# A change to a kernel

A Trainium2 kernel in Tile for eight cores. Each change is traced through the code before it is run; then its result is given, and at the end why.

## The inputs

From the reference program:

~~~python
kernel_name = 'mk_perceiver_d1_seqx_r2_82fbac'
~~~

The reference program's inputs, by name, type and shape, before any split over the cores:

~~~text
x: bfloat16 [4, 128, 512]
ctx_1024: bfloat16 [4, 2048, 512]
L0_xattn_cos: bfloat16 [2048, 32]
L0_xattn_sin: bfloat16 [2048, 32]
L0_xattn_ln_lat_g: bfloat16 [512]
L0_xattn_ln_lat_b: bfloat16 [512]
L0_xattn_ln_ctx_g: bfloat16 [512]
L0_xattn_ln_ctx_b: bfloat16 [512]
L0_xattn_Wq: bfloat16 [512, 1024]
L0_xattn_Wkv: bfloat16 [512, 2048]
L0_xattn_Wo: bfloat16 [1024, 512]
L0_xattn_bo: bfloat16 [512]
L0_attn_qkv_w: bfloat16 [512, 1536]
L0_attn_qkv_b: bfloat16 [1536]
L0_attn_proj_w: bfloat16 [512, 512]
L0_attn_proj_b: bfloat16 [512]
L0_ffn_router_w: bfloat16 [512, 8]
L0_ffn_sg: bfloat16 [512, 512]
L0_ffn_su: bfloat16 [512, 512]
L0_ffn_sd: bfloat16 [512, 512]
L0_ffn_wg: bfloat16 [8, 512, 512]
L0_ffn_wu: bfloat16 [8, 512, 512]
L0_ffn_wd: bfloat16 [8, 512, 512]
~~~

## The kernel

This version passes the check below.

~~~python
from concourse import bass, mybir
from concourse.libnrt import (
    PhysicalAddress,
    get_dma_mask_from_physical,
    logical_to_physical_core_id,
)
from concourse.kernels.custom_comms.operand import DstId, remote_transfer
from concourse.masks import make_identity
BF = mybir.dt.bfloat16
F32 = mybir.dt.float32
HF = mybir.dt.float16
ALU = mybir.AluOpType
AF = mybir.ActivationFunctionType
AX = mybir.AxisListType
ENG = mybir.EngineType
GROUPS = [list(range(8))]
AB = ("core_a", "core_b")
def input_shard_spec():
    return {
        "x": (AB, None, None),
        "ctx_1024": (AB, "hbm", None),
        "L0_xattn_cos": ("hbm", None),
        "L0_xattn_sin": ("hbm", None),
        "L0_ffn_sg": (None, "hbm"),
        "L0_ffn_su": (None, "hbm"),
        "L0_ffn_sd": ("hbm", None),
        "L0_ffn_wg": ("hbm", None, None),
        "L0_ffn_wu": ("hbm", None, None),
        "L0_ffn_wd": ("hbm", None, None),
    }
def _dst(arm, rank):
    logical = arm.logical - arm.logical % 8 + rank
    phys = logical_to_physical_core_id(logical, arm.node_id_4, trn_type="TRN2")
    pa = PhysicalAddress.from_phys(phys, node_id=arm.node_id_4)
    mask = get_dma_mask_from_physical(arm.pa.phys, phys)
    return DstId(rid=pa.rid, pnc=pa.pnc), mask
def kernel(tc, ins, outs):
    nc = tc.nc
    NH, NG, HG = 16, 4, 4
    SW = 272
    from contextlib import ExitStack
    with ExitStack() as es:
        P = es.enter_context(tc.sbuf_pool(name="const", bufs=1))
        W = es.enter_context(tc.sbuf_pool(name="work", bufs=2))
        PS = es.enter_context(tc.psum_pool(name="ps", bufs=2))
        def mm_tile(shape, dt=F32, name="mm"):
            return PS.tile(shape, dt, tag="mm", name=name, bufs=2)
        x_sb = P.tile([128, 512], BF, name="x_sb")
        ctx_sb = []
        csn = P.tile([128, 2, 8, 32], BF, name="csn")
        vecs = P.tile([16, 128], BF, name="vecs")
        rw = P.tile([128, 4, 8], BF, name="rw")
        sgu = P.tile([128, 4, 2, 256], BF, name="sgu")
        sdw = P.tile([128, 2, 512], BF, name="sdw")
        def w4(name, src):
            t = W.tile([128, 4, 512], BF, tag="w4", name=name, bufs=14)
            nc.sync.dma_start(out=t[:], in_=src)
            return t
        bo_bc = P.tile([128, 512], BF, name="bo_bc")
        brow = P.tile([1, 2048], BF, name="brow")
        ctx_v = ins["ctx_1024"][:, :, :].rearrange("o (p t) c -> p (o t) c", p=128)
        kv_v = ins["L0_xattn_Wkv"][:, :].rearrange("(k p) n -> p k n", p=128)
        dma = nc.sync.dma_start
        dma(out=x_sb[:], in_=ins["x"][0, :, :])
        for i in range(4):
            ct = W.tile([128, 2, 512], BF, tag="p2", name="ct", bufs=12)
            dma(out=ct[:], in_=ctx_v[:, 2 * i : 2 * i + 2, :])
            ctx_sb += [ct[:, 0, :], ct[:, 1, :]]
        for i, n in enumerate(("L0_xattn_ln_lat_g", "L0_xattn_ln_lat_b", "L0_xattn_ln_ctx_g", "L0_xattn_ln_ctx_b")):
            nc.scalar.dma_start(out=vecs[4 * i : 4 * i + 4, :], in_=ins[n][:].rearrange("(k p) -> k p", k=4))
        nc.scalar.dma_start(out=csn[:, 0], in_=ins["L0_xattn_cos"][:, :].rearrange("(p t) j -> p t j", p=128))
        nc.scalar.dma_start(out=csn[:, 1], in_=ins["L0_xattn_sin"][:, :].rearrange("(p t) j -> p t j", p=128))
        kpn = "(k p) n -> p k n"
        wq_v = ins["L0_xattn_Wq"][:, :].rearrange(kpn, p=128)
        wo_v = ins["L0_xattn_Wo"][:, :].rearrange(kpn, p=128)
        qkv_v = ins["L0_attn_qkv_w"][:, :].rearrange(kpn, p=128)
        wk, wq, wv, wo = [None] * 2, [None] * 2, [None] * 2, [None] * 2
        wk[0] = w4("wk0", kv_v[:, :, 0:512])
        wq[0] = w4("wq0", wq_v[:, :, 0:512])
        wq[1] = w4("wq1", wq_v[:, :, 512:1024])
        wk[1] = w4("wk1", kv_v[:, :, 512:1024])
        wv[0] = w4("wv0", kv_v[:, :, 1024:1536])
        wv[1] = w4("wv1", kv_v[:, :, 1536:2048])
        dma(out=bo_bc[:], in_=ins["L0_xattn_bo"][:].unsqueeze(0).to_broadcast([128, 512]))
        wo[0] = w4("wo0", wo_v[:, 0:4, :])
        wo[1] = w4("wo1", wo_v[:, 4:8, :])
        dma(out=brow[:, 0:1536], in_=ins["L0_attn_qkv_b"][:].unsqueeze(0))
        dma(out=brow[:, 1536:2048], in_=ins["L0_attn_proj_b"][:].unsqueeze(0))
        wqkv = [w4(f"wqkv{i}", qkv_v[:, :, 512 * i : 512 * i + 512]) for i in range(3)]
        wp = w4("wp", ins["L0_attn_proj_w"][:, :].rearrange(kpn, p=128))
        dma(out=rw[:], in_=ins["L0_ffn_router_w"][:, :].rearrange(kpn, p=128))
        dma(out=sgu[:, :, 0, :], in_=ins["L0_ffn_sg"][:, :].rearrange(kpn, p=128))
        dma(out=sgu[:, :, 1, :], in_=ins["L0_ffn_su"][:, :].rearrange(kpn, p=128))
        dma(out=sdw[:], in_=ins["L0_ffn_sd"][:, :].rearrange(kpn, p=128))
        wg, wu, wd = [], [], []
        for e in range(4):
            wg.append(w4(f"wg{e}", ins["L0_ffn_wg"][e, :, :].rearrange(kpn, p=128)))
            wu.append(w4(f"wu{e}", ins["L0_ffn_wu"][e, :, :].rearrange(kpn, p=128)))
            wd.append(w4(f"wd{e}", ins["L0_ffn_wd"][e, :, :].rearrange(kpn, p=128)))
        ident = P.tile([128, 128], BF, name="ident")
        make_identity(nc, ident[:])
        identh = P.tile([128, 128], HF, name="identh")
        nc.gpsimd.tensor_copy(out=identh[:], in_=ident[:])
        eps = P.tile([128, 1], F32, name="eps")
        nc.vector.memset(eps[:], 1e-5)
        m11 = P.tile([128, 1], F32, name="m11")
        nc.vector.memset(m11[:], -11.0)
        ones = P.tile([1, 128], BF, name="ones")
        nc.vector.memset(ones[:], 1.0)
        perm = P.tile([128, 128], HF, name="perm")
        for h in (0, 64):
            nc.gpsimd.tensor_copy(out=perm[:, h : h + 32], in_=ident[:, h + 32 : h + 64])
            nc.gpsimd.tensor_scalar(out=perm[:, h + 32 : h + 64], in0=ident[:, h : h + 32], scalar1=-1.0, scalar2=0.0, op0=ALU.mult, op1=ALU.add)
        bmask = P.tile([128, 128], BF, name="bmask")
        nc.gpsimd.memset(bmask[:], 0.0)
        for h in range(4):
            nc.gpsimd.memset(bmask[32 * h : 32 * h + 32, 32 * h : 32 * h + 32], 1.0)
        vt = P.tile([128, 8, NH, 65], HF, name="vt")
        nc.gpsimd.memset(vt[:, :, :, 64:65], 1.0)
        gath = P.tile([128, 8, 512], BF, name="gath")
        nc.gpsimd.memset(gath[:], 0.0)
        both = [P.tile([128, 2, SW // 2], F32, name=f"both{g}") for g in range(NG)]
        def rstd_of(var_ap, n, tag):
            std = W.tile([128, n], F32, tag="std" + tag, name="std")
            r = W.tile([128, n], F32, tag="rstd" + tag, name="rstd")
            nc.scalar.activation(out=std[:], in_=var_ap, func=AF.Sqrt, bias=eps[:], scale=1.0)
            nc.vector.reciprocal(out=r[:], in_=std[:])
            return r
        def layernorm(dst, src, tag):
            st = W.tile([128, 6], F32, tag="st" + tag, name="st")
            mv = W.tile([128, 2], F32, tag="mv" + tag, name="mv")
            nc.vector.bn_stats(out=st[:], in_=src)
            nc.vector.bn_aggr(out=mv[:], in_=st[:])
            r = rstd_of(mv[:, 1:2], 1, tag)
            nc.vector.tensor_scalar(out=dst, in0=src, scalar1=mv[:, 0:1], scalar2=r[:], op0=ALU.subtract, op1=ALU.mult)
        aff = P.tile([128, 16], F32, name="aff")
        pv = mm_tile([128, 16], BF, "pv")
        nc.tensor.transpose(pv[:], vecs[:], ident[0:16, 0:16])
        nc.vector.tensor_copy(out=aff[:], in_=pv[:])
        ctxn = []
        ctxT = P.tile([128, 4, 1024], BF, name="ctxT")
        for half in range(2):
            mvc = W.tile([128, 4, 2], F32, tag="mvc", name="mvc")
            for i in range(4):
                t = 4 * half + i
                st = W.tile([128, 6], F32, tag="stc", name="stc", bufs=4)
                nc.vector.bn_stats(out=st[:], in_=ctx_sb[t])
                nc.vector.bn_aggr(out=mvc[:, i, :], in_=st[:])
            r = rstd_of(mvc[:, :, 1], 4, "c")
            for i in range(4):
                t = 4 * half + i
                if i % 2 == 0:
                    cn = W.tile([128, 2, 512], HF, tag="p2", name="cn", bufs=12)
                    ctxn += [cn[:, 0, :], cn[:, 1, :]]
                nc.vector.tensor_scalar(out=ctxn[t], in0=ctx_sb[t], scalar1=mvc[:, i, 0:1], scalar2=r[:, i : i + 1], op0=ALU.subtract, op1=ALU.mult)
            for k in range(4):
                pt = mm_tile([128, 4, 128], HF, "ptc")
                for i in range(4):
                    nc.tensor.transpose(pt[:, i, :], ctxn[4 * half + i][:, 128 * k : 128 * k + 128], identh[:])
                dst = ctxT[:, k, 512 * half : 512 * half + 512]
                if k % 2 == 0:
                    nc.scalar.activation(out=dst, in_=pt[:].rearrange("p a b -> p (a b)"), func=AF.Identity, bias=aff[:, 12 + k : 13 + k], scale=aff[:, 8 + k : 9 + k])
                else:
                    nc.vector.tensor_scalar(out=dst, in0=pt[:].rearrange("p a b -> p (a b)"), scalar1=aff[:, 8 + k : 9 + k], scalar2=aff[:, 12 + k : 13 + k], op0=ALU.mult, op1=ALU.add)
        trig = P.tile([128, 2, 1024], HF, name="trig")
        for c in range(2):
            rep = W.tile([128, 8, 4, 32], BF, tag="rep", name="rep", bufs=1)
            nc.gpsimd.tensor_copy(out=rep[:], in_=csn[:, c].unsqueeze(2).to_broadcast([128, 8, 4, 32]))
            pt = mm_tile([128, 8, 128], BF, "ptt")
            for t in range(8):
                nc.tensor.transpose(pt[:, t, :], rep[:, t].rearrange("p a b -> p (a b)"), ident[:])
            nc.scalar.copy(out=trig[:, c, :], in_=pt[:].rearrange("p a b -> p (a b)"))
        xn = P.tile([128, 512], F32, name="xn")
        layernorm(xn[:], x_sb[:], "x")
        lat = P.tile([128, 512], HF, name="lat")
        layernorm(lat[:], xn[:], "y")
        latT = P.tile([128, 4, 128], HF, name="latT")
        pt = mm_tile([128, 4, 128], HF, "ptl")
        for k in range(4):
            nc.tensor.transpose(pt[:, k, :], lat[:, 128 * k : 128 * k + 128], identh[:])
        for k in range(4):
            nc.vector.tensor_scalar(out=latT[:, k, :], in0=pt[:, k, :], scalar1=aff[:, k : k + 1], scalar2=aff[:, 4 + k : 5 + k], op0=ALU.mult, op1=ALU.add)
        qT = P.tile([128, 8, 128], HF, name="qT")
        qsT = P.tile([128, 8, 128], HF, name="qsT")
        for jj in range(2):
            pq = mm_tile([128, 4, 128], F32, "pq")
            for j in range(4):
                for k in range(4):
                    nc.tensor.matmul(pq[:, j, :], wq[jj][:, k, 128 * j : 128 * j + 128], latT[:, k, :], start=k == 0, stop=k == 3)
            nc.scalar.mul(out=qT[:, 4 * jj : 4 * jj + 4, :], in_=pq[:], mul=0.125)
            pq2 = mm_tile([128, 4, 128], F32, "pq2")
            nc.tensor.matmul(pq2[:], perm[:], qT[:, 4 * jj : 4 * jj + 4, :], start=True, stop=True)
            nc.scalar.copy(out=qsT[:, 4 * jj : 4 * jj + 4, :], in_=pq2[:])
        xb = P.tile([128, 512], F32, name="xb")
        nc.gpsimd.tensor_tensor(out=xb[:], in0=x_sb[:], in1=bo_bc[:], op=ALU.add)
        negm = [both[g][:, 0, 132:136] for g in range(NG)]
        lsum = [both[g][:, 0, 128:132] for g in range(NG)]
        t1 = [None] * 8
        t2 = [None] * 8
        pT = [None] * NH
        def k_proj(j):
            kj = W.tile([128, 1024], HF, tag="kj", name="kj")
            for c in range(2):
                pk = mm_tile([128, 512], F32, "pk")
                for k in range(4):
                    nc.tensor.matmul(pk[:], wk[j // 4][:, k, 128 * (j % 4) : 128 * (j % 4) + 128], ctxT[:, k, 512 * c : 512 * c + 512], start=k == 0, stop=k == 3)
                nc.scalar.copy(out=kj[:, 512 * c : 512 * c + 512], in_=pk[:])
            t1[j] = W.tile([128, 1024], HF, tag="t1", name="t1")
            t2[j] = W.tile([128, 1024], HF, tag="t2", name="t2")
            nc.vector.tensor_tensor(out=t1[j][:], in0=kj[:], in1=trig[:, 0, :], op=ALU.mult)
            nc.gpsimd.tensor_tensor(out=t2[j][:], in0=kj[:], in1=trig[:, 1, :], op=ALU.mult)
        def v_proj(t):
            for c in range(2):
                pk = mm_tile([128, 512], F32, "pvv")
                for k in range(4):
                    nc.tensor.matmul(pk[:], ctxT[:, k, 128 * t : 128 * t + 128], wv[c][:, k, :], start=k == 0, stop=k == 3)
                nc.scalar.copy(out=vt[:, t, 8 * c : 8 * c + 8, 0:64], in_=pk[:].rearrange("p (h d) -> p h d", h=8))
        def scores(j):
            s = [PS.tile([128, 1024], F32, tag="s", name=f"s{a}", bufs=2) for a in range(2)]
            for c in range(2):
                cs = slice(512 * c, 512 * c + 512)
                for i, (qq, tt) in enumerate(((qT, t1[j]), (qsT, t2[j]))):
                    for a in range(2):
                        pr = slice(64 * a, 64 * a + 64)
                        nc.tensor.matmul(s[a][:, cs], qq[pr, j, :], tt[pr, cs], start=i == 0, stop=i == 1)
            for a in range(2):
                h = 2 * j + a
                g, hl = divmod(h, HG)
                sc = W.tile([128, 1024], F32, tag="sc", name="sc", bufs=2)
                mx = W.tile([128, 1], F32, tag="mx", name="mx", bufs=4)
                nc.vector.tensor_scalar(out=sc[:], in0=s[a][:], scalar1=11.0, scalar2=None, op0=ALU.min, op1=ALU.max, accum_out=mx[:])
                nm = negm[g][:, hl : hl + 1]
                nc.vector.tensor_scalar(out=nm, in0=mx[:], scalar1=-1.0, scalar2=11.0, op0=ALU.mult, op1=ALU.min)
                lo = W.tile([128, 1], F32, tag="lo", name="lo", bufs=4)
                nc.scalar.activation(out=lo[:], in_=nm, func=AF.Exp, bias=m11[:], scale=1.0)
                pr = W.tile([128, 1024], BF, tag="pr", name="pr", bufs=2)
                nc.scalar.activation(out=pr[:], in_=sc[:], func=AF.Exp, bias=nm, scale=1.0)
                pc = W.tile([128, 1024], BF, tag="pc", name="pc", bufs=2)
                nc.vector.tensor_scalar(out=pc[:], in0=pr[:], scalar1=lo[:], scalar2=None, op0=ALU.max)
                pp = PS.tile([128, 8, 128], BF, tag="pt", name="pp", bufs=1)
                for t in range(8):
                    nc.tensor.transpose(pp[:, t, :], pc[:, 128 * t : 128 * t + 128], ident[:])
                pT[h] = W.tile([128, 8, 128], BF, tag="p2", name=f"pT{h}", bufs=12)
                if a == 0:
                    nc.scalar.copy(out=pT[h][:], in_=pp[:])
                else:
                    nc.vector.tensor_copy(out=pT[h][:], in_=pp[:])
        def av(g):
            po = PS.tile([128, HG, 65], F32, tag="o", name="po", bufs=1)
            for hl in range(HG):
                h = g * HG + hl
                for t in range(8):
                    nc.tensor.matmul(po[:, hl, :], pT[h][:, t, :], vt[:, t, h, :], start=t == 0, stop=t == 7)
            nc.vector.tensor_copy(out=lsum[g], in_=po[:, :, 64])
            rl = W.tile([128, HG], F32, tag="rl", name="rl")
            nc.vector.reciprocal(out=rl[:], in_=lsum[g])
            nc.vector.tensor_tensor(
                out=both[g][:].bitcast(HF)[:, 0, 0:256].rearrange("p (h d) -> p h d", h=HG),
                in0=po[:, :, 0:64],
                in1=rl[:].unsqueeze(2).to_broadcast([128, HG, 64]),
                op=ALU.mult,
            )
        for j in range(8):
            k_proj(j)
            if j >= 1:
                scores(j - 1)
            if j < 4:
                v_proj(2 * j)
                v_proj(2 * j + 1)
            if j >= 5:
                av(j - 5)
        scores(7)
        av(3)
        with tc.collective(replica_groups=GROUPS, shared_outs=[b[:, 1, :] for b in both], sems=NG) as cc:
            sems = list(cc.sems)
            for g in range(NG):
                for arm in tc.SwitchCoreId([ENG.Pool], n=128):
                    to, mask = _dst(arm, (arm.logical % 8) ^ 1)
                    cc.remote_dma_fused([
                        remote_transfer(dst_ids=[to], dma_engine_mask=mask, remote_sem=sems[g].sem, src=both[g][:, 0, :], dst=both[g][:, 1, :])
                    ])
                cc.wait_inc(sems[g], 16, acquire=[both[g][:, 1, :]])
        oT = P.tile([128, 8, 128], HF, name="oT")
        for g in range(NG):
            bf32 = both[g]
            ls, nm = bf32[:, :, 128:132], bf32[:, :, 132:136]
            nM = W.tile([128, 4], F32, tag="nM", name="nM")
            nc.vector.tensor_tensor(out=nM[:], in0=nm[:, 0], in1=nm[:, 1], op=ALU.min)
            d = W.tile([128, 2, 4], F32, tag="dd", name="dd")
            nc.vector.tensor_tensor(out=d[:], in0=nM[:].unsqueeze(1).to_broadcast([128, 2, 4]), in1=nm, op=ALU.subtract)
            w = W.tile([128, 2, 4], F32, tag="ww", name="ww")
            nc.scalar.activation(out=w[:], in_=d[:], func=AF.Exp)
            wl = W.tile([128, 2, 4], F32, tag="wl", name="wl")
            nc.vector.tensor_tensor(out=wl[:], in0=w[:], in1=ls, op=ALU.mult)
            L = W.tile([128, 4], F32, tag="L", name="L")
            nc.vector.tensor_tensor(out=L[:], in0=wl[:, 0], in1=wl[:, 1], op=ALU.add)
            rL = W.tile([128, 4], F32, tag="rL", name="rL")
            nc.vector.reciprocal(out=rL[:], in_=L[:])
            al = W.tile([128, 2, 4], F32, tag="al", name="al")
            nc.vector.tensor_tensor(out=al[:], in0=wl[:], in1=rL[:].unsqueeze(1).to_broadcast([128, 2, 4]), op=ALU.mult)
            osc = W.tile([128, 2, 4, 64], HF, tag="osc", name="osc")
            for z in range(2):
                nc.vector.tensor_tensor(
                    out=osc[:, z],
                    in0=both[g][:].bitcast(HF)[:, z, 0:256].rearrange("p (h d) -> p h d", h=4),
                    in1=al[:, z].unsqueeze(2).to_broadcast([128, 4, 64]),
                    op=ALU.mult,
                )
            po = mm_tile([128, 2, 128], F32, "poT")
            for cc2 in range(2):
                for z in range(2):
                    nc.tensor.matmul(po[:, cc2, :], osc[:, z, 2 * cc2 : 2 * cc2 + 2, :].rearrange("p h d -> p (h d)"), identh[:], start=z == 0, stop=z == 1)
            nc.scalar.copy(out=oT[:, 2 * g : 2 * g + 2, :], in_=po[:])
        py = PS.tile([128, 512], F32, tag="s", name="py", bufs=2)
        for k in range(8):
            nc.tensor.matmul(py[:], oT[:, k, :], wo[k // 4][:, k % 4, :], start=k == 0, stop=k == 7)
        x1 = P.tile([128, 512], F32, name="x1")
        nc.vector.tensor_tensor(out=x1[:], in0=py[:], in1=xb[:], op=ALU.add)
        def transposed(src, name):
            ptb = mm_tile([128, 4, 128], HF, "ptb")
            for k in range(4):
                nc.tensor.transpose(ptb[:, k, :], src[:, 128 * k : 128 * k + 128], identh[:])
            dst = P.tile([128, 4, 128], HF, name=name)
            nc.vector.tensor_copy(out=dst[:], in_=ptb[:])
            return dst
        x1n = P.tile([128, 512], HF, name="x1n")
        layernorm(x1n[:], x1[:], "b")
        x1T = transposed(x1n, "x1T")
        def nat_proj(c, tag):
            pz = PS.tile([128, 512], F32, tag=tag, name="pz" + tag, bufs=2)
            nc.tensor.matmul(pz[:], ones[:], brow[:, 512 * c : 512 * c + 512], start=True, stop=False)
            for k in range(4):
                nc.tensor.matmul(pz[:], x1T[:, k, :], wqkv[c][:, k, :], start=False, stop=k == 3)
            return pz
        def inv_norm(pz, tag):
            sq = W.tile([128, 512], F32, tag="sq", name="sq")
            nc.scalar.activation(out=sq[:], in_=pz[:], func=AF.Square)
            ss = W.tile([128, 16], F32, tag="ss" + tag, name="ss")
            nc.vector.reduce_sum(out=ss[:], in_=sq[:].rearrange("p (h d) -> p h d", h=16), axis=AX.X)
            nn = W.tile([128, 16], F32, tag="nn" + tag, name="nn")
            nc.scalar.activation(out=nn[:], in_=ss[:], func=AF.Sqrt)
            nc.vector.tensor_scalar(out=nn[:], in0=nn[:], scalar1=1e-12, scalar2=None, op0=ALU.max)
            rr = W.tile([128, 16], F32, tag="rr" + tag, name="rr")
            nc.vector.reciprocal(out=rr[:], in_=nn[:])
            return rr
        def scaled(pz, rr, name):
            o = P.tile([128, 512], HF, name=name)
            nc.vector.tensor_tensor(
                out=o[:].rearrange("p (h d) -> p h d", h=16),
                in0=pz[:].rearrange("p (h d) -> p h d", h=16),
                in1=rr[:].unsqueeze(2).to_broadcast([128, 16, 32]),
                op=ALU.mult,
            )
            return o
        pk = nat_proj(1, "s")
        rk = inv_norm(pk, "k")
        pq = nat_proj(0, "s")
        rq = inv_norm(pq, "q")
        kn = scaled(pk, rk, "kn")
        qn = scaled(pq, rq, "qn")
        pvv = nat_proj(2, "mm")
        vb = P.tile([128, 512], HF, name="vb")
        nc.scalar.copy(out=vb[:], in_=pvv[:])
        qnT = transposed(qn, "qnT")
        pkv = PS.tile([128, 4, 128], F32, tag="s", name="pkv", bufs=2)
        for g in range(4):
            gs = slice(128 * g, 128 * g + 128)
            nc.tensor.matmul(pkv[:, g, :], kn[:, gs], vb[:, gs], start=True, stop=True)
        kvm = P.tile([128, 4, 128], HF, name="kvm")
        nc.vector.tensor_tensor(out=kvm[:], in0=pkv[:], in1=bmask[:].unsqueeze(1).to_broadcast([128, 4, 128]), op=ALU.mult)
        pa = PS.tile([128, 4, 128], F32, tag="s", name="pa", bufs=2)
        for g in range(4):
            nc.tensor.matmul(pa[:, g, :], kvm[:, g, :], qnT[:, g, :], start=True, stop=True)
        aT = P.tile([128, 4, 128], HF, name="aT")
        nc.scalar.copy(out=aT[:], in_=pa[:])
        p2 = PS.tile([128, 512], F32, tag="s", name="p2", bufs=2)
        nc.tensor.matmul(p2[:], ones[:], brow[:, 1536:2048], start=True, stop=False)
        for g in range(4):
            nc.tensor.matmul(p2[:], aT[:, g, :], wp[:, g, :], start=False, stop=g == 3)
        x2 = P.tile([128, 512], F32, name="x2")
        nc.vector.tensor_tensor(out=x2[:], in0=p2[:], in1=x1[:], op=ALU.add)
        x2n = P.tile([128, 512], HF, name="x2n")
        layernorm(x2n[:], x2[:], "f")
        x2T = transposed(x2n, "x2T")
        plg = PS.tile([128, 8], F32, tag="o", name="plg", bufs=1)
        for k in range(4):
            nc.tensor.matmul(plg[:], x2T[:, k, :], rw[:, k, :], start=k == 0, stop=k == 3)
        lg = P.tile([128, 8], F32, name="lg")
        nc.vector.tensor_copy(out=lg[:], in_=plg[:])
        top = P.tile([128, 8], F32, name="top")
        nc.vector.max(out=top[:], in_=lg[:])
        nmx = P.tile([128, 1], F32, name="nmx")
        nc.vector.tensor_scalar(out=nmx[:], in0=top[:, 0:1], scalar1=-1.0, scalar2=None, op0=ALU.mult)
        ex = P.tile([128, 8], F32, name="ex")
        zz = P.tile([128, 1], F32, name="zz")
        nc.scalar.activation(out=ex[:], in_=lg[:], func=AF.Exp, bias=nmx[:], scale=1.0, accum_out=zz[:])
        cwe = P.tile([128, 8], F32, name="cwe")
        s2 = P.tile([128, 1], F32, name="s2")
        nc.vector.scalar_tensor_tensor(out=cwe[:], in0=lg[:], scalar=top[:, 1:2], in1=ex[:], op0=ALU.is_ge, op1=ALU.mult, accum_out=s2[:])
        den = P.tile([128, 1], F32, name="den")
        nc.vector.tensor_scalar(out=den[:], in0=zz[:], scalar1=1e-9, scalar2=s2[:], op0=ALU.mult, op1=ALU.add)
        rden = P.tile([128, 1], F32, name="rden")
        nc.vector.reciprocal(out=rden[:], in_=den[:])
        cw8 = P.tile([128, 8], F32, name="cw8")
        nc.vector.tensor_scalar(out=cw8[:], in0=cwe[:], scalar1=rden[:], scalar2=None, op0=ALU.mult)
        pid = nc.vector.partition_id()
        cw = P.tile([128, 4], F32, name="cw")
        nc.vector.tensor_copy(out=cw[:], in_=cw8[:, bass.ds((pid % 2) * 4, 4)])
        acc = P.tile([128, 512], F32, name="acc")
        def glu(pg, pu, n, name):
            sl = W.tile([128, n], BF, tag="sl", name="sl")
            nc.scalar.activation(out=sl[:], in_=pg, func=AF.Silu)
            hh = W.tile([128, n], BF, tag="hh", name="hh")
            nc.vector.tensor_tensor(out=hh[:], in0=pu, in1=sl[:], op=ALU.mult)
            return hh
        psh = mm_tile([128, 2, 256], F32, "psh")
        for u in range(2):
            for ft in range(2):
                for k in range(4):
                    nc.tensor.matmul(psh[:, u, 128 * ft : 128 * ft + 128], sgu[:, k, u, 128 * ft : 128 * ft + 128], x2T[:, k, :], start=k == 0, stop=k == 3)
        hs = glu(psh[:, 0, :], psh[:, 1, :], 256, "sh")
        hts = [(hs, None)]
        for e in range(4):
            pg = PS.tile([128, 512], F32, tag="s", name="pg", bufs=2)
            pu = PS.tile([128, 512], F32, tag="mm", name="pu", bufs=2)
            for dst, w in ((pg, wg), (pu, wu)):
                for ft in range(4):
                    for k in range(4):
                        nc.tensor.matmul(dst[:, 128 * ft : 128 * ft + 128], w[e][:, k, 128 * ft : 128 * ft + 128], x2T[:, k, :], start=k == 0, stop=k == 3)
            hh = glu(pg[:], pu[:], 512, f"e{e}")
            if e == 0:
                pd = PS.tile([128, 512], F32, tag="o", name="pds", bufs=1)
                for ft in range(2):
                    nc.tensor.matmul(pd[:], hs[:, 128 * ft : 128 * ft + 128], sdw[:, ft, :], start=ft == 0, stop=ft == 1)
                nc.vector.scalar_tensor_tensor(out=acc[:], in0=x2[:], scalar=0.5, in1=pd[:], op0=ALU.mult, op1=ALU.add)
            pd = PS.tile([128, 512], F32, tag="pt" if e % 2 else "o", name="pd", bufs=1)
            for ft in range(4):
                nc.tensor.matmul(pd[:], hh[:, 128 * ft : 128 * ft + 128], wd[e][:, ft, :], start=ft == 0, stop=ft == 3)
            if e < 3:
                nc.vector.scalar_tensor_tensor(out=acc[:], in0=pd[:], scalar=cw[:, e : e + 1], in1=acc[:], op0=ALU.mult, op1=ALU.add)
            else:
                part = P.tile([128, 512], BF, name="part")
                nc.vector.scalar_tensor_tensor(out=part[:], in0=pd[:], scalar=cw[:, e : e + 1], in1=acc[:], op0=ALU.mult, op1=ALU.add)
        with tc.collective(replica_groups=GROUPS, shared_outs=[gath[:]], sems=1, stream="fin") as cc:
            (arr,) = cc.sems
            for arm in tc.SwitchCoreId([ENG.Pool], n=256):
                r = arm.logical % 8
                to, mask = _dst(arm, 0)
                cc.remote_dma_fused([
                    remote_transfer(dst_ids=[to], dma_engine_mask=mask, remote_sem=arr.sem, src=part[:], dst=gath[:, r, :])
                ])
                if r == 0:
                    cc.wait_inc(arr, 4 * 16 + 4 * 8, acquire=[gath[:]])
        res = W.tile([128, 4, 512], BF, tag="sc", name="res", bufs=2)
        gv = gath[:].rearrange("p (b h) c -> p b h c", h=2)
        for b in range(4):
            nc.vector.tensor_tensor(out=res[:, b, :], in0=gv[:, b, 0, :], in1=gv[:, b, 1, :], op=ALU.add)
            nc.sync.dma_start(out=outs[0][b, :, :], in_=res[:, b, :])
~~~

## The check

Each version is built for the chip and then run in the instruction-level simulator with its race detector on. The run must end, and the outputs must be finite and agree with the reference within bounds. A version can fail by a data race, a semaphore race, a deadlock, NaN or inf, wrong values, a read of memory that it has not written, or a refusal by the build. The simulator fills memory that was never written with NaN and refuses most reads of bytes that still belong to an earlier tile. Tile gives a tile its slot at its first write; tiles of one tag take their slots in the order in which the code first writes them, while other ready work may be reordered; a deadlock over slots is found when the kernel is built.

## Change 1, to the kernel above

~~~diff
--- before.py
+++ after.py
@@ -61,11 +61,12 @@
         ctx_v = ins["ctx_1024"][:, :, :].rearrange("o (p t) c -> p (o t) c", p=128)
         kv_v = ins["L0_xattn_Wkv"][:, :].rearrange("(k p) n -> p k n", p=128)
         dma = nc.sync.dma_start
-        dma(out=x_sb[:], in_=ins["x"][0, :, :])
         for i in range(4):
             ct = W.tile([128, 2, 512], BF, tag="p2", name="ct", bufs=12)
             dma(out=ct[:], in_=ctx_v[:, 2 * i : 2 * i + 2, :])
             ctx_sb += [ct[:, 0, :], ct[:, 1, :]]
+            if i == 1:
+                dma(out=x_sb[:], in_=ins["x"][0, :, :])
         for i, n in enumerate(("L0_xattn_ln_lat_g", "L0_xattn_ln_lat_b", "L0_xattn_ln_ctx_g", "L0_xattn_ln_ctx_b")):
             nc.scalar.dma_start(out=vecs[4 * i : 4 * i + 4, :], in_=ins[n][:].rearrange("(k p) -> k p", k=4))
         nc.scalar.dma_start(out=csn[:, 0], in_=ins["L0_xattn_cos"][:, :].rearrange("(p t) j -> p t j", p=128))
@@ -77,9 +78,9 @@
         wk, wq, wv, wo = [None] * 2, [None] * 2, [None] * 2, [None] * 2
         wk[0] = w4("wk0", kv_v[:, :, 0:512])
         wq[0] = w4("wq0", wq_v[:, :, 0:512])
+        wv[0] = w4("wv0", kv_v[:, :, 1024:1536])
+        wk[1] = w4("wk1", kv_v[:, :, 512:1024])
         wq[1] = w4("wq1", wq_v[:, :, 512:1024])
-        wk[1] = w4("wk1", kv_v[:, :, 512:1024])
-        wv[0] = w4("wv0", kv_v[:, :, 1024:1536])
         wv[1] = w4("wv1", kv_v[:, :, 1536:2048])
         dma(out=bo_bc[:], in_=ins["L0_xattn_bo"][:].unsqueeze(0).to_broadcast([128, 512]))
         wo[0] = w4("wo0", wo_v[:, 0:4, :])
@@ -101,8 +102,6 @@
         make_identity(nc, ident[:])
         identh = P.tile([128, 128], HF, name="identh")
         nc.gpsimd.tensor_copy(out=identh[:], in_=ident[:])
-        eps = P.tile([128, 1], F32, name="eps")
-        nc.vector.memset(eps[:], 1e-5)
         m11 = P.tile([128, 1], F32, name="m11")
         nc.vector.memset(m11[:], -11.0)
         ones = P.tile([1, 128], BF, name="ones")
@@ -117,14 +116,10 @@
             nc.gpsimd.memset(bmask[32 * h : 32 * h + 32, 32 * h : 32 * h + 32], 1.0)
         vt = P.tile([128, 8, NH, 65], HF, name="vt")
         nc.gpsimd.memset(vt[:, :, :, 64:65], 1.0)
-        gath = P.tile([128, 8, 512], BF, name="gath")
-        nc.gpsimd.memset(gath[:], 0.0)
         both = [P.tile([128, 2, SW // 2], F32, name=f"both{g}") for g in range(NG)]
         def rstd_of(var_ap, n, tag):
-            std = W.tile([128, n], F32, tag="std" + tag, name="std")
             r = W.tile([128, n], F32, tag="rstd" + tag, name="rstd")
-            nc.scalar.activation(out=std[:], in_=var_ap, func=AF.Sqrt, bias=eps[:], scale=1.0)
-            nc.vector.reciprocal(out=r[:], in_=std[:])
+            nc.gpsimd.tensor_scalar(out=r[:], in0=var_ap, scalar1=1e-5, scalar2=-0.5, op0=ALU.add, op1=ALU.pow)
             return r
         def layernorm(dst, src, tag):
             st = W.tile([128, 6], F32, tag="st" + tag, name="st")
@@ -137,42 +132,39 @@
         pv = mm_tile([128, 16], BF, "pv")
         nc.tensor.transpose(pv[:], vecs[:], ident[0:16, 0:16])
         nc.vector.tensor_copy(out=aff[:], in_=pv[:])
-        ctxn = []
-        ctxT = P.tile([128, 4, 1024], BF, name="ctxT")
+        ctxT = W.tile([128, 4, 1024], HF, tag="big", name="ctxT", bufs=1)
+        xn = P.tile([128, 512], F32, name="xn")
+        lat = P.tile([128, 512], HF, name="lat")
         for half in range(2):
-            mvc = W.tile([128, 4, 2], F32, tag="mvc", name="mvc")
-            for i in range(4):
-                t = 4 * half + i
-                st = W.tile([128, 6], F32, tag="stc", name="stc", bufs=4)
-                nc.vector.bn_stats(out=st[:], in_=ctx_sb[t])
-                nc.vector.bn_aggr(out=mvc[:, i, :], in_=st[:])
-            r = rstd_of(mvc[:, :, 1], 4, "c")
-            for i in range(4):
-                t = 4 * half + i
-                if i % 2 == 0:
-                    cn = W.tile([128, 2, 512], HF, tag="p2", name="cn", bufs=12)
-                    ctxn += [cn[:, 0, :], cn[:, 1, :]]
-                nc.vector.tensor_scalar(out=ctxn[t], in0=ctx_sb[t], scalar1=mvc[:, i, 0:1], scalar2=r[:, i : i + 1], op0=ALU.subtract, op1=ALU.mult)
+            ptc = [
+                PS.tile([128, 4, 128], HF, tag="s", name="ptc", bufs=2) if k % 2 else mm_tile([128, 4, 128], HF, "ptc")
+                for k in range(4)
+            ]
+            for pr in range(2):
+                mvc = W.tile([128, 2, 2], F32, tag="mvc", name="mvc", bufs=4)
+                ts = [4 * half + 2 * pr, 4 * half + 2 * pr + 1]
+                for i, t in enumerate(ts):
+                    st = W.tile([128, 6], F32, tag="stc", name="stc", bufs=4)
+                    nc.vector.bn_stats(out=st[:], in_=ctx_sb[t])
+                    nc.vector.bn_aggr(out=mvc[:, i, :], in_=st[:])
+                r = rstd_of(mvc[:, :, 1], 2, "c")
+                cn = W.tile([128, 2, 512], HF, tag="p2", name="cn", bufs=12)
+                nc.vector.tensor_scalar(out=cn[:, 0, :], in0=ctx_sb[ts[0]], scalar1=mvc[:, 0, 0:1], scalar2=r[:, 0:1], op0=ALU.subtract, op1=ALU.mult)
+                nmr = W.tile([128, 1], F32, tag="nmr", name="nmr", bufs=4)
+                nc.vector.scalar_tensor_tensor(out=nmr[:], in0=mvc[:, 1, 0:1], scalar=-1.0, in1=r[:, 1:2], op0=ALU.mult, op1=ALU.mult)
+                nc.scalar.activation(out=cn[:, 1, :], in_=ctx_sb[ts[1]], func=AF.Identity, bias=nmr[:], scale=r[:, 1:2])
+                for i, t in enumerate(ts):
+                    for k in range(4):
+                        nc.tensor.transpose(ptc[k][:, t % 4, :], cn[:, i, 128 * k : 128 * k + 128], identh[:])
             for k in range(4):
-                pt = mm_tile([128, 4, 128], HF, "ptc")
-                for i in range(4):
-                    nc.tensor.transpose(pt[:, i, :], ctxn[4 * half + i][:, 128 * k : 128 * k + 128], identh[:])
                 dst = ctxT[:, k, 512 * half : 512 * half + 512]
+                src = ptc[k][:].rearrange("p a b -> p (a b)")
                 if k % 2 == 0:
-                    nc.scalar.activation(out=dst, in_=pt[:].rearrange("p a b -> p (a b)"), func=AF.Identity, bias=aff[:, 12 + k : 13 + k], scale=aff[:, 8 + k : 9 + k])
+                    nc.scalar.activation(out=dst, in_=src, func=AF.Identity, bias=aff[:, 12 + k : 13 + k], scale=aff[:, 8 + k : 9 + k])
                 else:
-                    nc.vector.tensor_scalar(out=dst, in0=pt[:].rearrange("p a b -> p (a b)"), scalar1=aff[:, 8 + k : 9 + k], scalar2=aff[:, 12 + k : 13 + k], op0=ALU.mult, op1=ALU.add)
-        trig = P.tile([128, 2, 1024], HF, name="trig")
-        for c in range(2):
-            rep = W.tile([128, 8, 4, 32], BF, tag="rep", name="rep", bufs=1)
-            nc.gpsimd.tensor_copy(out=rep[:], in_=csn[:, c].unsqueeze(2).to_broadcast([128, 8, 4, 32]))
-            pt = mm_tile([128, 8, 128], BF, "ptt")
-            for t in range(8):
-                nc.tensor.transpose(pt[:, t, :], rep[:, t].rearrange("p a b -> p (a b)"), ident[:])
-            nc.scalar.copy(out=trig[:, c, :], in_=pt[:].rearrange("p a b -> p (a b)"))
-        xn = P.tile([128, 512], F32, name="xn")
-        layernorm(xn[:], x_sb[:], "x")
-        lat = P.tile([128, 512], HF, name="lat")
+                    nc.vector.tensor_scalar(out=dst, in0=src, scalar1=aff[:, 8 + k : 9 + k], scalar2=aff[:, 12 + k : 13 + k], op0=ALU.mult, op1=ALU.add)
+            if half == 0:
+                layernorm(xn[:], x_sb[:], "x")
         layernorm(lat[:], xn[:], "y")
         latT = P.tile([128, 4, 128], HF, name="latT")
         pt = mm_tile([128, 4, 128], HF, "ptl")
@@ -182,7 +174,7 @@
             nc.vector.tensor_scalar(out=latT[:, k, :], in0=pt[:, k, :], scalar1=aff[:, k : k + 1], scalar2=aff[:, 4 + k : 5 + k], op0=ALU.mult, op1=ALU.add)
         qT = P.tile([128, 8, 128], HF, name="qT")
         qsT = P.tile([128, 8, 128], HF, name="qsT")
-        for jj in range(2):
+        def q_proj(jj):
             pq = mm_tile([128, 4, 128], F32, "pq")
             for j in range(4):
                 for k in range(4):
@@ -191,6 +183,13 @@
             pq2 = mm_tile([128, 4, 128], F32, "pq2")
             nc.tensor.matmul(pq2[:], perm[:], qT[:, 4 * jj : 4 * jj + 4, :], start=True, stop=True)
             nc.scalar.copy(out=qsT[:, 4 * jj : 4 * jj + 4, :], in_=pq2[:])
+        trig = P.tile([128, 2, 1024], HF, name="trig")
+        def trig_tables():
+            for c in range(2):
+                pt = PS.tile([128, 8, 128], F32, tag="s", name="ptt", bufs=2)
+                for t in range(8):
+                    nc.tensor.matmul(pt[:, t, :], csn[:, c, t, :].unsqueeze(1).to_broadcast([128, 4, 32]), ident[:], start=True, stop=True)
+                nc.scalar.copy(out=trig[:, c, :], in_=pt[:].rearrange("p a b -> p (a b)"))
         xb = P.tile([128, 512], F32, name="xb")
         nc.gpsimd.tensor_tensor(out=xb[:], in0=x_sb[:], in1=bo_bc[:], op=ALU.add)
         negm = [both[g][:, 0, 132:136] for g in range(NG)]
@@ -209,13 +208,13 @@
             t2[j] = W.tile([128, 1024], HF, tag="t2", name="t2")
             nc.vector.tensor_tensor(out=t1[j][:], in0=kj[:], in1=trig[:, 0, :], op=ALU.mult)
             nc.gpsimd.tensor_tensor(out=t2[j][:], in0=kj[:], in1=trig[:, 1, :], op=ALU.mult)
-        def v_proj(t):
-            for c in range(2):
-                pk = mm_tile([128, 512], F32, "pvv")
-                for k in range(4):
-                    nc.tensor.matmul(pk[:], ctxT[:, k, 128 * t : 128 * t + 128], wv[c][:, k, :], start=k == 0, stop=k == 3)
-                nc.scalar.copy(out=vt[:, t, 8 * c : 8 * c + 8, 0:64], in_=pk[:].rearrange("p (h d) -> p h d", h=8))
-        def scores(j):
+        def v_proj(c, t):
+            pk = mm_tile([128, 512], F32, "pvv")
+            for k in range(4):
+                nc.tensor.matmul(pk[:], ctxT[:, k, 128 * t : 128 * t + 128], wv[c][:, k, :], start=k == 0, stop=k == 3)
+            nc.scalar.copy(out=vt[:, t, 8 * c : 8 * c + 8, 0:64], in_=pk[:].rearrange("p (h d) -> p h d", h=8))
+        pcs = [None] * NH
+        def scores_a(j):
             s = [PS.tile([128, 1024], F32, tag="s", name=f"s{a}", bufs=2) for a in range(2)]
             for c in range(2):
                 cs = slice(512 * c, 512 * c + 512)
@@ -235,8 +234,12 @@
                 nc.scalar.activation(out=lo[:], in_=nm, func=AF.Exp, bias=m11[:], scale=1.0)
                 pr = W.tile([128, 1024], BF, tag="pr", name="pr", bufs=2)
                 nc.scalar.activation(out=pr[:], in_=sc[:], func=AF.Exp, bias=nm, scale=1.0)
-                pc = W.tile([128, 1024], BF, tag="pc", name="pc", bufs=2)
-                nc.vector.tensor_scalar(out=pc[:], in0=pr[:], scalar1=lo[:], scalar2=None, op0=ALU.max)
+                pcs[h] = W.tile([128, 1024], BF, tag="pc", name="pc", bufs=4)
+                nc.vector.tensor_scalar(out=pcs[h][:], in0=pr[:], scalar1=lo[:], scalar2=None, op0=ALU.max)
+        def scores_b(j):
+            for a in range(2):
+                h = 2 * j + a
+                pc = pcs[h]
                 pp = PS.tile([128, 8, 128], BF, tag="pt", name="pp", bufs=1)
                 for t in range(8):
                     nc.tensor.transpose(pp[:, t, :], pc[:, 128 * t : 128 * t + 128], ident[:])
@@ -260,28 +263,8 @@
                 in1=rl[:].unsqueeze(2).to_broadcast([128, HG, 64]),
                 op=ALU.mult,
             )
-        for j in range(8):
-            k_proj(j)
-            if j >= 1:
-                scores(j - 1)
-            if j < 4:
-                v_proj(2 * j)
-                v_proj(2 * j + 1)
-            if j >= 5:
-                av(j - 5)
-        scores(7)
-        av(3)
-        with tc.collective(replica_groups=GROUPS, shared_outs=[b[:, 1, :] for b in both], sems=NG) as cc:
-            sems = list(cc.sems)
-            for g in range(NG):
-                for arm in tc.SwitchCoreId([ENG.Pool], n=128):
-                    to, mask = _dst(arm, (arm.logical % 8) ^ 1)
-                    cc.remote_dma_fused([
-                        remote_transfer(dst_ids=[to], dma_engine_mask=mask, remote_sem=sems[g].sem, src=both[g][:, 0, :], dst=both[g][:, 1, :])
-                    ])
-                cc.wait_inc(sems[g], 16, acquire=[both[g][:, 1, :]])
         oT = P.tile([128, 8, 128], HF, name="oT")
-        for g in range(NG):
+        def combine(g):
             bf32 = both[g]
             ls, nm = bf32[:, :, 128:132], bf32[:, :, 132:136]
             nM = W.tile([128, 4], F32, tag="nM", name="nM")
@@ -311,9 +294,56 @@
                 for z in range(2):
                     nc.tensor.matmul(po[:, cc2, :], osc[:, z, 2 * cc2 : 2 * cc2 + 2, :].rearrange("p h d -> p (h d)"), identh[:], start=z == 0, stop=z == 1)
             nc.scalar.copy(out=oT[:, 2 * g : 2 * g + 2, :], in_=po[:])
+        def wo_part(g):
+            for k in (2 * g, 2 * g + 1):
+                nc.tensor.matmul(py[:], oT[:, k, :], wo[k // 4][:, k % 4, :], start=k == 0, stop=k == 7)
+        def send(cc, g):
+            for arm in tc.SwitchCoreId([ENG.Pool], n=128):
+                to, mask = _dst(arm, (arm.logical % 8) ^ 1)
+                for gg in g:
+                    cc.remote_dma_fused([
+                        remote_transfer(dst_ids=[to], dma_engine_mask=mask, remote_sem=sems[gg].sem, src=both[gg][:, 0, :], dst=both[gg][:, 1, :])
+                    ])
+            for gg in g:
+                cc.wait_inc(sems[gg], 16, acquire=[both[gg][:, 1, :]])
+        v_units = {j: [(0, 2 * j), (0, 2 * j + 1)] for j in range(4)}
+        v_units[4] = [(1, 0), (1, 1), (1, 2)]
+        v_units[5] = [(1, 3), (1, 4)]
+        v_units[6] = [(1, 5), (1, 6)]
+        v_units[7] = [(1, 7)]
+        with tc.collective(replica_groups=GROUPS, shared_outs=[b[:, 1, :] for b in both], sems=NG) as cc:
+            sems = list(cc.sems)
+            trig_tables()
+            q_proj(0)
+            k_proj(0)
+            for j in range(8):
+                scores_a(j)
+                if j == 2:
+                    q_proj(1)
+                if j < 7:
+                    k_proj(j + 1)
+                for c, t in v_units[j]:
+                    v_proj(c, t)
+                if j == 4:
+                    av(0)
+                if j == 5:
+                    av(1)
+                    send(cc, (0, 1))
+                if j == 7:
+                    av(2)
+                    send(cc, (2,))
+                    combine(0)
+                    combine(1)
+                scores_b(j)
+            av(3)
+            send(cc, (3,))
         py = PS.tile([128, 512], F32, tag="s", name="py", bufs=2)
-        for k in range(8):
-            nc.tensor.matmul(py[:], oT[:, k, :], wo[k // 4][:, k % 4, :], start=k == 0, stop=k == 7)
+        wo_part(0)
+        wo_part(1)
+        combine(2)
+        wo_part(2)
+        combine(3)
+        wo_part(3)
         x1 = P.tile([128, 512], F32, name="x1")
         nc.vector.tensor_tensor(out=x1[:], in0=py[:], in1=xb[:], op=ALU.add)
         def transposed(src, name):
@@ -441,6 +471,8 @@
             else:
                 part = P.tile([128, 512], BF, name="part")
                 nc.vector.scalar_tensor_tensor(out=part[:], in0=pd[:], scalar=cw[:, e : e + 1], in1=acc[:], op0=ALU.mult, op1=ALU.add)
+        gath = W.tile([128, 8, 512], BF, tag="big", name="gath", bufs=1)
+        nc.gpsimd.memset(gath[:], 0.0)
         with tc.collective(replica_groups=GROUPS, shared_outs=[gath[:]], sems=1, stream="fin") as cc:
             (arr,) = cc.sems
             for arm in tc.SwitchCoreId([ENG.Pool], n=256):
~~~

### Trace

1. Hunks in order.
   - The `x_sb` load moves behind the second `ct` load.
   - The `w4` order becomes wk0, wq0, wv0, wk1, wq1, wv1.
   - `eps` goes, and `gath` with its memset leaves the prologue.
   - `rstd_of` becomes one Pool `add`/`pow`.
   - `ctxT` becomes HF under tag `big`, bufs 1.
   - The context loop works in pairs, with four `ptc` tiles over tags `mm` and `s`. A new `nmr` feeds a ScalarE normalise.
   - `trig` comes from matmuls into tag `s`; `rep` goes.
   - `q_proj` becomes a function, and `v_proj(t)` becomes `v_proj(c, t)`. `scores` splits in two, with `pc` at bufs 4.
   - `combine`, `wo_part` and `send` become functions, and the first collective now encloses the attention loop.
   - `gath` returns late under tag `big`.

2. Loads. Does the new order starve a slot? Tag `w4` has 14 slots. The first twelve loads end at `wp`, and `wg0` and `wu0` make fourteen. `wd0` is first to wait, for a released projection weight. Weights up to `wp` are already issued, so the sync queue can stall there without withholding anything attention needs. `bo_bc`, `rw`, `sgu` and `sdw` also precede the stall. It closes.

3. `eps`. Its only reader was the removed Sqrt in `rstd_of`. The new line computes `(var + 1e-5)` to the power `-0.5`, which equals the reciprocal root. Input `mvc[:, :, 1]` is [128,2] and `r` is [128,2]. Both are F32 in SBUF, so Pool reads no PSUM. The Trainium skill does not say whether Pool takes `pow`; a small doubt stays.

4. Pair loop, half 0, pr 0: ts = [0, 1]. `cn[:, 0]` is (x - mean)·r. For the other tile, `nmr` = (mean·-1)·r, and Identity(x·r + nmr) is the same expression. `nmr`'s two tensor inputs span all partitions and start in quadrant 0, so the cross-quadrant hang on the VectorE page does not apply. Last trip, half 1, pr 1: ts = [6, 7], and `t % 4` gives 2 and 3. All four column blocks of each `ptc` are written before its evacuation.

5. PSUM. Tag `mm` has 2 one-bank slots, `s` has 2 two-bank slots, and `pt` and `o` have one bank each: 2 + 4 + 1 + 1 = 8. First writes in half 0 go k = 0 (mm), 1 (s), 2 (mm), 3 (s), which is exactly two of each. `pv` shares `mm` and is freed by the `aff` copy. Could half 1 wait for ever? Half 0's evacuations are written earlier and need only `aff` and finished transposes, so no cycle appears. Interleaved transposes do not accumulate. They are unit step with 128 elements, so the 2-byte pairing rule of the Trainium skill's PSUM page is met.

6. `trig_tables`. The stationary operand is `csn[:, c, t, :].unsqueeze(1).to_broadcast([128, 4, 32])`, 128 columns with a zero step over the four copies. `csn[:, c, t, j]` for partition p lands at row 32a + j, column p, as the old transpose of `rep` did. Each output is 128 fp32 = 512 bytes, so t = 0..3 fill one bank and t = 4..7 the next. Every `start=True` clears bits but not the finished neighbours' data, by the PSUM page. BF values times one are exact. Is a zero-step stationary legal? The zero step varies a free dimension and dim 0 still walks 128 partitions. No printed rule forbids it, though acceptance by the builder is not shown.

7. Mixed dtypes. `wk` BF with `ctxT` HF is new. The old code multiplied `wq` BF by `latT` HF and `oT` HF by `wo` BF, so both orders were already exercised. Normalised values fit HF.

8. Attention order.
   - j = 0: `scores_a(0)` needs `q_proj(0)` and `k_proj(0)`, both earlier. It also precedes `k_proj(1)`, so `t1`/`t2` hold two live tiles at most.
   - j = 2: `q_proj(1)` writes head pairs 4–7, first read at j = 4.
   - j = 4: `av(0)` reads pT0–3 from `scores_b(0)` and `scores_b(1)`, and V columns c = 0 for all t, finished at j = 3.
   - j = 5: `av(1)` reads pT4–7.
   - j = 7: `(1, 7)` is written before `av(2)`, so c = 1 is whole: 3 + 2 + 2 + 1 = 8 units. `av(2)` reads pT8–11.
   - `av(3)` follows `scores_b(7)`.

9. Slots. Tag `p2`: four `ct`, four `cn` and pT0–3 fill 12. pT4–11 take the spent `ct` and `cn` slots. pT12 is written at j = 6, after `av(0)` released pT0–3. `pc` needs at most two tiles per j before `scores_b(j)`, against four slots. `combine`'s `po` uses `mm`, evacuated into `oT`.

10. Sends. `both[g][:, 0, :]` has fp32 columns 0–127 from `av`, 128–131 `lsum`, 132–135 `negm`: 136 in all, complete before each send. `send(cc, (0, 1))` issues both DMAs before either wait. Pool then waits for the peer, while `k_proj(7)`'s `t2` lies behind on Pool. Can two cores block each other? A peer's sends need nothing that follows this wait, and both precede its own waits. Later sends (2) and (3) have the same shape. Each semaphore still gets one transfer and `wait_inc(sems[gg], 16)`.

11. `shared_outs` is now named before any write of `both`. Does the tile have a slot then? Each `both{g}` lies in a bufs 1 pool with no competitor, so its address is not contested. How the builder binds it at entry is not printed. `combine(0)` and `combine(1)` read half 1 inside the block, after the `acquire` for g = 0 and 1.

12. `py` is a closure name, assigned before `wo_part(0)`. Its `s` slot follows `scores_a(7)`'s readers. k runs 0..7 with start at 0 and stop at 7. The `combine` matmuls in between target an `mm` bank, so they do not clear `py`'s bits.

13. `gath` under `big`: both tiles are 8192 bytes. The memset must wait for the last `v_proj` reader of `ctxT`, long past. Could a peer land in core 0's slot while `ctxT` is live? A collective's peers wait for its ready signals, and the entry with `shared_outs=[gath[:]]` is traced after the memset. Peer data therefore follows the memset, and `wait_inc` guards `gv`.

14. Space: `gath` sharing frees 8192 bytes and `rep` frees 2048, while `pc` adds 4096. The remainder is small tiles, so use falls.

15. No fault follows from the printed lines. The riskiest new access is the remote write into `gath` over `ctxT`'s old bytes, closed by the memset ahead of the collective entry with `shared_outs=[gath[:]]`. Remaining doubt rests on builder acceptance: the broadcast stationary, Pool `pow`, two DMAs per `SwitchCoreId` arm with `n=128`, and the long collective body. The forecast is a pass.

Verdict before the run: it passes the check (chance of passing: 72 in 100).

### Result

The version was refused by the build.

~~~text
AssertionError: tensor_scalar on nc.gpsimd: op0=add and op1=pow must each be one of bypass, add, subtract, mult, max, min, is_equal, is_gt, is_ge, is_le, is_lt, the Pool engine's TENSOR_SCALAR op set (neuron-cc: NCC_IXCG966 "Instruction engine check failed (Pool)"; a bit-vector op pair is a Vector-engine-only form there, NCC_IBIR766). not_equal and the bit-vector ops run on nc.vector.tensor_scalar; divide, pow, mod and abs_max on neither engine's tensor_scalar
~~~

## Trying a fix

The build refuses tensor_scalar on nc.gpsimd because op1=pow lies outside Pool's listed set; op0=add is in it. Step 3 left this as a doubt only. The sole such line is the one in rstd_of, where the change replaced a ScalarE Sqrt and a VectorE reciprocal by add 1e-5, then power -0.5. The message excludes pow from both engines' tensor_scalar, so renaming the engine would not help. A repair has to supply 1/sqrt(var + 1e-5) by accepted operations: the Sqrt activation with an eps bias tile, then reciprocal. Mending the helper covers every layernorm and context pair. The other Pool tensor_scalar, for perm, uses mult and add, both in the set.

~~~diff
--- before.py
+++ after.py
@@ -103,4 +103,6 @@
         identh = P.tile([128, 128], HF, name="identh")
         nc.gpsimd.tensor_copy(out=identh[:], in_=ident[:])
+        eps = P.tile([128, 1], F32, name="eps")
+        nc.vector.memset(eps[:], 1e-5)
         m11 = P.tile([128, 1], F32, name="m11")
         nc.vector.memset(m11[:], -11.0)
@@ -120,5 +122,7 @@
         def rstd_of(var_ap, n, tag):
             r = W.tile([128, n], F32, tag="rstd" + tag, name="rstd")
-            nc.gpsimd.tensor_scalar(out=r[:], in0=var_ap, scalar1=1e-5, scalar2=-0.5, op0=ALU.add, op1=ALU.pow)
+            std = W.tile([128, n], F32, tag="std" + tag, name="std")
+            nc.scalar.activation(out=std[:], in_=var_ap, func=AF.Sqrt, bias=eps[:], scale=1.0)
+            nc.vector.reciprocal(out=r[:], in_=std[:])
             return r
         def layernorm(dst, src, tag):
~~~

The refused operation is gone, and the Sqrt and reciprocal forms are those of the passing kernel, now on [128,2] or [128,1] inputs. The std tiles add only small SBUF tags and are released by their reciprocal, so no slot cycle arises. The refusal came while the code was being built, so later novelties remain untested: the zero-step broadcast stationary, two DMAs in one arm, and the attention loop inside the collective. These carry most of the risk. Chance of passing: 66 in 100.

The patched version was refused by the build.

~~~text
AssertionError: matmul: the stationary operand (lhsT) lowers to [[512, 128], [0, 4], [1, 32]], which must be a [K, M] pattern with exactly one free dimension (got 3 dims including the partition dim); slice or rearrange lhsT so its free dims merge (the compiler back end: "RHS AP can only have one free dimension")
~~~

### A second try, on top of the first

The first fault is gone: no pow message remains, and the build now reaches a second fault that it hid. The message gives a stationary operand of [[512, 128], [0, 4], [1, 32]]. csn holds 2·8·32 = 512 elements per partition, hence [512, 128]. The slice has 32 columns of step 1, and unsqueeze with to_broadcast adds four copies of step 0. A step of 0 cannot merge with 32 elements of step 1, so two free dimensions remain where one is required. Step 6 left that acceptance open; the change's new trig_tables matmul set it off. A repair can store the four copies so that they merge into 128 unit-step columns. The old rep tile supplies exactly that, and the new matmul stays. The other stationary operands slice or merge to one free dimension.

~~~diff
--- before.py
+++ after.py
@@ -191,7 +191,9 @@
         def trig_tables():
             for c in range(2):
+                rep = W.tile([128, 8, 4, 32], BF, tag="rep", name="rep", bufs=1)
+                nc.gpsimd.tensor_copy(out=rep[:], in_=csn[:, c].unsqueeze(2).to_broadcast([128, 8, 4, 32]))
                 pt = PS.tile([128, 8, 128], F32, tag="s", name="ptt", bufs=2)
                 for t in range(8):
-                    nc.tensor.matmul(pt[:, t, :], csn[:, c, t, :].unsqueeze(1).to_broadcast([128, 4, 32]), ident[:], start=True, stop=True)
+                    nc.tensor.matmul(pt[:, t, :], rep[:, t].rearrange("p a b -> p (a b)"), ident[:], start=True, stop=True)
                 nc.scalar.copy(out=trig[:, c, :], in_=pt[:].rearrange("p a b -> p (a b)"))
         xb = P.tile([128, 512], F32, name="xb")
~~~

Each rep[:, t] now merges to 128 unit-step columns, as it did in the passing kernel's transposes, and products with the identity stay exact. The tile costs 2048 bytes per partition, less than the sharing of gath and ctxT frees after the larger pc tag. With bufs=1 the second copy waits for the first eight matmuls, which need nothing later. The long collective body and the paired sends in one arm are still untested and keep the main risk. Chance of passing: 73 in 100.

The patched version passed the check.

The run confirms that both refusals are gone; the patched version was not run on a chip. The patch cures both faults for the check. No run tested the `rep` hunk without the Sqrt and reciprocal hunk. Given up are the single Pool instruction in `rstd_of`, so the square root is back on ScalarE, and the removal of `rep` with its 2048 bytes and two Pool copies. The matmul form of `trig_tables` stays.

## Why change 1 failed

The deciding rule is the builder's: each op of a Pool `tensor_scalar` must be in that engine's op set. Before the change, ScalarE took the root and VectorE the reciprocal, so no `tensor_scalar` had to supply a power.

A second rule lay behind it: outside the DoubleRow modes, a matmul's stationary operand may have one free dimension besides the partition dimension. A broadcast with step 0 does not merge with the unit-step columns beside it. The `rep` copy had protected the trig tables by storing the four copies in memory.

On a chip. The build refuses this version, so no program exists and nothing reaches a chip.

The trace in hindsight. Step 3 went wrong in its weighing. It met the deciding line, checked the algebra, shapes, dtype and SBUF placement, then wrote "a small doubt stays". Whether the engine takes the op was the open question, and the forecast went on as if it were nearly closed.

The printed code gave a warning: every other Pool `tensor_scalar` or `tensor_tensor` uses mult or add, and no line of the passing kernel uses `ALU.pow`.

Step 6 asked the right question about the zero-step stationary operand, but let "No printed rule forbids it" carry the forecast. The second run showed that the builder refuses it. The removed code had first copied the broadcast into `rep`, which was a reason to weigh that doubt more.

Step 10 is also false where it says "Pool then waits for the peer". `cc.wait_inc` as written executes nothing and holds no engine; later accesses to its `acquire=` buffers wait, and the `t2` work on Pool is not held. The patched version passes with those sends unchanged.

To carry over. When a change moves arithmetic to a Pool `tensor_scalar`, check `op0` and `op1` each against that engine's op set before checking the values; `pow` is in neither Pool's nor VectorE's `tensor_scalar`. When it feeds a matmul a broadcast stationary operand, check that its free dimensions merge into one.
